# A change to a kernel

A Trainium2 kernel in raw Bass. Each change is traced through the code before it is run; then its result is given, and at the end why.

## The inputs

The reference program's inputs, by name, type and shape:

~~~text
x: float32 [8, 256, 512]
ctx_512: float32 [8, 256, 128]
L0_attn_W_qkv: float32 [512, 4096]
L0_attn_W_z: float32 [512, 2048]
L0_attn_W_b: float32 [512, 16]
L0_attn_W_a: float32 [512, 16]
L0_attn_conv_w: float32 [4096, 4]
L0_attn_dt_bias: float32 [16]
L0_attn_A_log: float32 [16]
L0_attn_norm_weight: float32 [128]
L0_attn_W_out: float32 [2048, 512]
L0_xattn_Wc: float32 [512, 512]
L0_xattn_bc: float32 [512]
L0_ffn_w_gate: float32 [2048, 512]
L0_ffn_w_up: float32 [2048, 512]
L0_ffn_w_down: float32 [512, 2048]
~~~

## The kernel

This version passes the check below. Parts that the changes do not touch are left out, as marked.

~~~python
from contextlib import ExitStack
import concourse.bass as bass
from concourse import mybir
F32 = mybir.dt.float32
F32R = mybir.dt.float32r
F16 = mybir.dt.float16
BF16 = mybir.dt.bfloat16
F8 = mybir.dt.float8e4
I32 = mybir.dt.int32
ALU = mybir.AluOpType
ACT = mybir.ActivationFunctionType
AX_X = mybir.AxisListType.X
P = 128
B, T, D = 8, 256, 512
KT = D // P
TT = B * T // P
HK, HV, DK = 8, 16, 128
# ... lines 18 to 23 stand in the diff
HALVES = (slice(0, H), slice(H, P))
LN_EPS = 1e-5
EPS = 1e-6
# ... lines 27 to 32 left out
def clear_semaphores(nc, first, last):
    with nc.Block() as block:
        @block.vector
        def _(dve):
# ... lines 37 to 43 stand in the diff
    sh.ident, sh.neg_half = ident, neg_half
    sh.ident16 = keep("ident16", [P, P], F16)
    sh.ones = keep("ones", [P, P], F32)
    sh.mask_ge = keep("mask_ge", [P, P], F32)
    sh.mask_gt = keep("mask_gt", [P, P], F32)
    sh.mask_lt = keep("mask_lt", [P, P], F32)
    sh.ones_r = keep("ones_r", [P, P], F32R)
    sh.mask_lt_r = keep("mask_lt_r", [P, P], F32R)
    sh.join_mask = keep("join_mask", [P, LEVELS, H], F16)
    sh.xn_hi = keep("xn_hi", [P, KT, B * T], F32R)
    sh.xn_lo = keep("xn_lo", [P, KT, B * T], F32R)
# ... lines 55 to 60 stand in the diff
        def ps(name, shape, dt):
            return st.enter_context(nc.psum_tensor(name, shape, dt))
        def sem(name):
            return st.enter_context(nc.semaphore(name))
        x_sb = sb("x_sb", [P, TT, D], F32)
        w_ba = sb("w_ba", [P, KT, 2 * HV], F32)
        conv_raw = sb("conv_raw", [P, 4 * HK, TAPS], F32)
# ... lines 68 to 91 left out
        ps_t = [ps(f"ps_t{i}", [P, D], F32) for i in range(2)]
# ... lines 93 to 95 left out
        ps_tail = ps("ps_tail", [P, TT * HV], F32)
        x_in, small_in = [sem(f"x_in{k}") for k in range(2)], sem("small_in")
        const, consts_done = sem("const"), sem("consts_done")
# ... lines 99 to 105 stand in the diff
            @block.sync
            def _(sp):
                def load(i, k):
                    sp.dma_start(x_sb[:, bass.ds(2 * i + k, 1), :], x.rearrange("b (k p) d -> p (b k) d", p=P)[
                        :, bass.ds(2 * i + k, 1), :]).then_inc(x_in[k], 16)
                for k in range(2):
# ... lines 112 to 117 stand in the diff
                        load(i, k)
                sp.dma_start(conv_raw[:, :, :], conv_w.rearrange("(n p) j -> p n j", p=P)).then_inc(small_in, 16)
# ... lines 120 to 125 stand in the diff
                    for k in range(2):
                        pool.wait_ge(ln_var, 2 * i + k + 1)
                        pool.tensor_tensor(rstd[:, odd, k:k + 1], var_eps[:, odd, k:k + 1], sh.neg_half[:, 0:1],
                                           ALU.pow).then_inc(rstd_done, 1)
                def low_part(i, odd):
                    for k in range(2):
                        pool.wait_ge(hi_done, 2 * i + k + 1)
# ... lines 133 to 138 stand in the diff
                pool.affine_select(out=sh.mask_ge[:, :], in_=sh.ones[:, :], compare_op=ALU.is_ge, fill=0.0, base=0,
                                   pattern=[[1, P]], channel_multiplier=-1).then_inc(const, 1)
                pool.wait_ge(const, 3)
                pool.affine_select(out=sh.ident[:, :], in_=sh.mask_ge[:, :], compare_op=ALU.is_ge, fill=0.0, base=0,
                                   pattern=[[-1, P]], channel_multiplier=1).then_inc(consts_done, 1)
                pool.sem_inc(lo_done, BEFORE)
# ... lines 145 to 181 left out
            def _(dve):
# ... lines 183 to 195 left out
                def normalise(i, odd):
                    for k in range(2):
# ... lines 198 to 200 left out
                        dve.tensor_scalar(xn[:, k, :], x_sb[:, bass.ds(2 * i + k, 1), :].rearrange("p a d -> p (a d)"),
                                          moments[:, odd, k, 0:1], rstd[:, odd, k:k + 1],
                                          ALU.subtract, ALU.mult).then_inc(xn_done, 1)
                def high_part(i, odd):
                    for k in range(2):
# ... lines 206 to 211 stand in the diff
                normalise(0, 0)
                with dve.Fori(1, R // 2) as j:
# ... lines 214 to 216 left out
                        high_part(2 * j + odd - 2, odd)
                normalise(R - 1, 1)
# ... lines 219 to 226 stand in the diff
                dve.wait_ge(gate_act, 1)
                dve.tensor_tensor(y[:, :, :], ps_ba[:, :, HV:], bcast(bias_row[:, :], 1, TT), ALU.add).then_inc(gate_dve, 1)
                dve.wait_ge(gate_act, 3)
                dve.tensor_scalar(beta[:, :, :], beta[:, :, :], 0.5, 0.5, ALU.mult, ALU.add).then_inc(gate_dve, 1)
                dve.tensor_scalar(u[:, :, :], ya[:, :, :], 1.0, None, ALU.add).then_inc(gate_dve, 1)
                dve.wait_ge(gate_dve, 3)
                dve.tensor_scalar(um1[:, :, :], u[:, :, :], -1.0, None, ALU.add).then_inc(gate_dve, 1)
                dve.wait_ge(gate_dve, 4)
                dve.tensor_scalar(is0[:, :, :], um1[:, :, :], 0.0, None, ALU.is_equal).then_inc(gate_dve, 1)
                dve.wait_ge(gate_dve, 5)
# ... lines 237 to 242 stand in the diff
                dve.wait_ge(gate_dve, 8)
                dve.tensor_tensor(ln_u[:, :, :], ln_u[:, :, :], is0[:, :, :], ALU.add).then_inc(gate_dve, 1)
# ... lines 245 to 247 left out
                dve.scalar_tensor_tensor(out=y[:, :, :], in0=y[:, :, :], scalar=0.0, in1=ln_u[:, :, :],
                                         op0=ALU.max, op1=ALU.add).then_inc(gate_dve, 1)
                dve.wait_ge(gate_dve, 11)
# ... lines 251 to 260 stand in the diff
                dve.wait_ge(gate_dve, 17)
                for k in range(2):
                    for at, src in ((2 * k, beta), (6, e_tail) if k == 0 else (4, e_cum), (8 + 2 * k, g_hi[:, :, :].bitcast(F32)),
# ... lines 264 to 269 stand in the diff
                    for k in range(2):
                        pe.wait_ge(xn_done, 2 * i + k + 1)
                        if not isinstance(i, int) or i:
                            pe.wait_ge(xt_done, 2 * i)
                        for c in range(KT):
                            last = pe.transpose(ps_t[k][:, c * P:(c + 1) * P], xn[:, k, c * P:(c + 1) * P], sh.ident[:, :])
# ... lines 276 to 291 left out
                transposes(R - 1)
                for i in (R - 2, R - 1):
                    gate_products(i, i % 2)
                pe.wait_ge(ba_done, R + BEFORE)
# ... lines 296 to 306 stand in the diff
                    for k in range(2):
                        act.wait_ge(transposed, 2 * i + k + 1)
                        act.wait_ge(lo_done, 2 * i - 2 + BEFORE)
                        act.wait_ge(ba_ps, i - 1 + BEFORE)
                        act.activation(xn_t[:, odd, k, :], ps_t[k][:, :], ACT.Copy).then_inc(xt_done, 1)
# ... lines 312 to 317 stand in the diff
                    for odd in range(2):
                        copy_turned(2 * j + odd - 1, 1 - odd)
                        copy_gates(2 * j + odd - 2, odd)
# ... lines 321 to 326 stand in the diff
                act.activation(ya[:, :, :], y[:, :, :], ACT.Abs).then_inc(gate_act, 1)
# ... lines 328 to 338 stand in the diff
    with ExitStack() as st:
        def sb(name, shape, dt):
            return st.enter_context(nc.sbuf_tensor(name, shape, dt))
        def sem(name):
            return st.enter_context(nc.semaphore(name))
# ... lines 344 to 364 stand in the diff
        gate = sb("gate", [P, 2, 4], F32)
        gate_off = sb("gate_off", [P, 2, 4], F32)
# ... lines 367 to 378 left out
        g_cols = sb("g_cols", [P, 2, 8], F32)
# ... lines 380 to 384 left out
        inv_r = [sb(f"inv_r{s}", [P, 4, P], F32R) for s in S]
# ... lines 386 to 395 left out
        proj = [st.enter_context(nc.psum_tensor(f"proj{i}", [P, N2], F32)) for i in range(2)]
# ... lines 397 to 399 left out
        w_in = [sem(f"w_in{i}") for i in range(RAW)]
        w_hi_done, w_lo_done = sem("w_hi_done"), sem("w_lo_done")
        proj_ps = sem("proj_ps")
        proj_ev = sem("proj_ev")
        conv, taps_done = sem("conv"), sem("taps_done")
        th_done, silu_done = sem("th_done"), sem("silu_done")
        sq_done, ss_ps, ss_done, len_done = sem("sq_done"), sem("ss_ps"), sem("ss_done"), sem("len_done")
        inv_done, eps_done = sem("inv_done"), sem("eps_done")
        z_th_done, z_done = sem("z_th_done"), sem("z_done")
        gate_done, cols_done = sem("gate_done"), sem("cols_done")
# ... lines 410 to 413 left out
        kk_ps, qk_ps, d_ps, mask_done = two("kk_ps"), two("qk_ps"), two("d_ps"), two("mask_done")
        kk_done, qk_done, kk_off_done, qk_off_done = two("kk_done"), two("qk_done"), two("kk_off_done"), two("qk_off_done")
        decay_done, a_done, half_done, ia_done = two("decay_done"), two("a_done"), two("half_done"), two("ia_done")
        low_done, quarter_go = two("low_done"), sem("quarter_go")
        v_ps, v_done, x0_done, t0_ps = two("v_ps"), two("v_done"), two("x0_done"), two("t0_ps")
        r_ps, r_done, x_ps, x_done, t_ps, t_done = (two("r_ps"), two("r_done"), two("x_ps"), two("x_done"), two("t_ps"),
                                                    two("t_done"))
        w_ps, w0_done, aw_ps, res_done, w_done = two("w_ps"), two("w0_done"), two("aw_ps"), two("res_done"), two("w_done")
        wd_done, yz_ps, v2_done, vr_done, off_done = (two("wd_done"), two("yz_ps"), two("v2_done"), two("vr_done"),
# ... lines 423 to 476 stand in the diff
                        sp.wait_ge(out_done[s], n + 1)
                        sp.dma_start(out_t[bass.ds(n, 1), s, :, :].rearrange("a p c -> p (a c)"),
                                     o_out[s][:, :, :].rearrange("p e t -> p (e t)")).then_inc(out_dma[s], 16)
# ... lines 480 to 492 stand in the diff
                for n in (STEPS, STEPS + 1):
                    store(n)
                for s in S:
                    sp.wait_ge(out_dma[s], 16 * (STEPS + 2 + FIRST))
            @block.tensor
            def _(pe):
                def project(n, g, p, first, last):
                    tok = bass.ds(N2 * p, N2)
                    for part in range(first, last):
                        j, k = part // KT, part % KT
                        if k == 0:
# ... lines 504 to 508 left out
                            else:
                                pe.wait_ge(proj_ev, TILES * n + j - 1)
                        cols = slice(P * j, P * j + P)
                        out = proj[j % 2][:, :]
                        pe.matmul(out, w_lo[:, k, cols], sh.xn_hi[:, k, tok], start=(k == 0), stop=False)
                        pe.matmul(out, w_hi[:, k, cols], sh.xn_lo[:, k, tok], start=False, stop=False)
                        product = pe.matmul(out, w_hi[:, k, cols], sh.xn_hi[:, k, tok], start=False, stop=(k == KT - 1))
# ... lines 516 to 526 stand in the diff
                              stop=True).then_inc(d_ps[s], 1)
                def scores(n):
                    k = qkv[:, 1, :]
                    blocks = [(slice(T * s, T * s + P), slice(T * s + P, T * s + T), slice(T * s, T * s + T)) for s in S]
# ... lines 531 to 541 left out
                def values(n):
                    for s in S:
                        pe.wait_ge(kk_off_done[s], n + 1)
                        pe.wait_ge(silu_done, 3 * n + 1)
                        for hb in range(4):
                            k, e = hb // 2, hb % 2
                            at = T * s + P * k
# ... lines 549 to 652 left out
                def step(n, g, p):
# ... lines 654 to 698 left out
                    if projects:
                        decay_sums(n + 1, 0, n + 1)
                    for s in S:
                        correct(n, 1, s)
                    if projects:
                        decay_sums(n + 1, 1, n + 1)
# ... lines 705 to 712 stand in the diff
                for s in S:
                    to_channels(STEPS + 1, s, False)
            @block.scalar
            def _(act):
                def tile_copy(n, j):
                    act.wait_ge(proj_ps, TILES * n + j + 1)
                    src = proj[j % 2][:, :]
                    if j < 4:
                        by_batch = src.rearrange("p (b t) -> p b t", b=2)
                        act.wait_ge(conv, CONVS * n + FIRST)
                        act.activation(conv_in[:, j, :, TAPS - 1:], by_batch, ACT.Copy)
                        act.wait_ge(*((qk_ps[1], n + 1) if j < 2 else (v_ps[1], n + 1)))
                        act.activation(qkv[:, j, :].rearrange("p (b t) -> p b t", b=2), by_batch, ACT.Copy,
                                       scale=taps[:, j, TAPS - 1:]).then_inc(proj_ev, 1)
                    else:
                        act.wait_ge(z_done, n + 1 + FIRST)
                        act.activation(z_raw[:, j - 4, :], src, ACT.Copy).then_inc(proj_ev, 1)
                def split(g, j):
                    act.wait_ge(w_in[j % RAW], 16 * (TILES // RAW * g + j // RAW + 1))
# ... lines 732 to 740 stand in the diff
                                                      scale=g_cols[:, s, 4 * i + hb:4 * i + hb + 1])
                        last.then_inc(mask_done[s], 1)
                def squares(n):
                    for s in S:
                        act.wait_ge(o0_done[s], n + FIRST)
# ... lines 746 to 750 left out
                def step(n, project, this_g, next_g):
# ... lines 752 to 768 left out
                    def value_copies(s):
# ... lines 770 to 772 left out
                        for k in range(2):
                            last = act.activation(v[s][:, 2 * k:2 * k + 2, :], bank_a[s][:, 2 * k:2 * k + 2, :], ACT.Copy,
                                                  scale=k_len[:, 2 * s + k:2 * s + k + 1])
# ... lines 776 to 834 left out
                    for s in S:
                        for e in range(2):
                            last = act.activation(o_off[s][:, e, :], bank_b[s][:, 2 + e, :], ACT.Copy,
                                                  scale=gate_off[:, s, e:e + 1])
                        last.then_inc(off_done[s], 1)
                    w_copy(1)
                    if project:
                        tile_copy(n, 5)
                        act.wait_ge(proj_ev, TILES * n + TILES)
                        act.activation(z_th[:, :, :], z_raw[:, :, :], ACT.Tanh, scale=0.5).then_inc(z_th_done, 1)
# ... lines 845 to 855 stand in the diff
                step(STEPS, False, None, None)
                squares(STEPS + 1)
            @block.vector
            def _(dve):
                def tap(n, j, k):
                    at = 2 * k + j if j < 2 else CONVS // 4 * j + k
# ... lines 862 to 868 left out
                def silu(n, i):
                    tiles, places = (slice(2, 4), slice(0, 2)) if i == 0 else (slice(i - 1, i), slice(i - 1, i))
                    dve.wait_ge(th_done, 2 * n + (1 if i == 0 else 2))
                    dve.scalar_tensor_tensor(out=qkv[:, tiles, :], in0=th[:, places, :], scalar=1.0, in1=qkv[:, tiles, :],
                                             op0=ALU.add, op1=ALU.mult).then_inc(silu_done, 1)
                def split(j, count):
                    dve.wait_ge(w_hi_done, count)
                    cols = slice(P * j, P * j + P)
                    dve.tensor_tensor(w_lo[:, :, cols], w_raw[j % RAW][:, :, :], w_hi[:, :, cols].bitcast(F32),
                                      ALU.subtract).then_inc(w_lo_done, 1)
# ... lines 879 to 899 left out
                def key_gate(n):
                    dve.wait_ge(ss_done, n)
                    dve.reciprocal(k_inv[:, :], sumsq[:, 4:8]).then_inc(inv_done, 1)
                    dve.wait_ge(inv_done, n)
                    dve.tensor_tensor(gate[:, :, :].rearrange("p s (k e) -> p s k e", k=2),
                                      sh.gates[:, bass.ds(2 * n, 2), 0:4].rearrange("p s (k e) -> p s k e", k=2),
                                      bcast(k_inv[:, :].rearrange("p (s k) -> p s k", k=2), 3, 2),
                                      ALU.mult).then_inc(gate_done, 1)
                def off_gate(n):
                    for s in S:
                        dve.wait_ge(off_done[s], n)
                        dve.wait_ge(ovar[s], n)
                    dve.tensor_copy(gate_off[:, :, 0:2], sh.gates[:, bass.ds(2 * n, 2), 4:6])
                    dve.tensor_tensor(gate_off[:, :, 2:4], sh.gates[:, bass.ds(2 * n, 2), 6:8],
                                      bcast(k_inv[:, :].rearrange("p (s k) -> p s k", k=2)[:, :, 0], 2, 2),
                                      ALU.mult).then_inc(gate_done, 1)
                    dve.tensor_copy(q_eps_last[:, :], q_eps[:, :]).then_inc(eps_done, 1)
                    dve.wait_ge(eps_done, 2 * n - 1)
                    dve.tensor_scalar(q_eps[:, :], sumsq[:, 0:4], float(DK) * EPS, None, ALU.mult).then_inc(eps_done, 1)
                def head_taps(g):
                    dve.wait_ge(conv, CONVS * PAIRS * g + FIRST)
                    by_kind = sh.conv_half[:, 0:2 * HK, :].rearrange("p (a h) j -> p a h j", a=2)
                    dve.tensor_copy(taps[:, 0:2, :], by_kind[:, :, g, :])
                    dve.tensor_copy(taps[:, 2:4, :], sh.conv_half[:, 2 * HK + 2 * g:2 * HK + 2 * g + 2, :]).then_inc(taps_done, 1)
                def step(n, project, this_g, next_g):
# ... lines 925 to 1038 left out
                    if project:
                        off_gate(n + 1)
                    if next_g is not None:
                        head_taps(next_g)
                    for s in S:
                        dve.wait_ge(o_ps[s], 2 * n + 2)
# ... lines 1045 to 1055 stand in the diff
                step(STEPS, False, None, None)
                for s in S:
                    dve.wait_ge(ovar[s], STEPS + 1)
                dve.wait_ge(eps_done, 2 * STEPS)
# ... lines 1060 to 1064 left out
            def _(pool):
# ... lines 1066 to 1073 left out
                def step(n, project):
                    normalise(n)
                    for s in S:
                        pool.wait_ge(a_done[s], n + 1)
                        pool.tensor_tensor(ia_t[s][:, :, :], a_t[s][:, :, :], bcast(sh.ident[:, :], 1, 4),
                                           ALU.add).then_inc(ia_done[s], 1)
                    if project:
                        pool.wait_ge(ss_done, n + 1)
# ... lines 1082 to 1090 stand in the diff
def attend(nc, ident, neg_half, x, ctx_in, out_t, W_out, Wc, bc, w_gate, w_up, w_down, x2_dram, xq_dram, wq_dram):
    HEADS, GROUPS, HD = 16, 4, 32
    PER = HEADS // GROUPS
# ... lines 1094 to 1101 left out
    RAW = 3
    CHUNKS = 6
    with ExitStack() as st:
        def sb(name, shape, dt):
            return st.enter_context(nc.sbuf_tensor(name, shape, dt))
        def sem(name):
            return st.enter_context(nc.semaphore(name))
# ... lines 1109 to 1164 left out
        ps_t = st.enter_context(nc.psum_tensor("ps_c", [P, D], F32))
# ... lines 1166 to 1175 left out
        t_ps, q_done, s_ps, max_done, exp_done = two("t1_ps"), two("q_done"), two("s_ps"), two("max_done"), two("exp_done")
# ... lines 1177 to 1192 left out
        with nc.Block() as block:
# ... lines 1194 to 1313 left out
            def _(pe):
                PIECES = 4 * KE // 2
                def project(b, first, last):
                    for piece in range(first, last):
                        u, e, i = piece // KE, piece // (KE // 2) % 2, piece % (KE // 2)
                        if isinstance(b, int) and b == 0 and e == 0:
                            pe.wait_ge(wo_lo_done, 2 * i + 2)
                        if i == 0:
                            pe.wait_ge(o_lo_done[e], 2 * b + u + 1)
                            if e == 0:
                                pe.wait_ge(x1_done[1 - u], b + u)
                        for g in (2 * i, 2 * i + 1):
                            k = 2 * g + e
                            begin, end = e == 0 and g == 0, e == 1 and g == KE - 1
                            pe.matmul(ps_y[:, :], o_lo[e][:, g, :], wo_hi[:, k, :], start=begin, stop=False)
                            pe.matmul(ps_y[:, :], o_hi[e][:, g, :], wo_lo[:, k, :], start=False, stop=False)
                            product = pe.matmul(ps_y[:, :], o_hi[e][:, g, :], wo_hi[:, k, :], start=False, stop=end)
                        if i == KE // 2 - 1:
                            product.then_inc(y_ps[u] if e else o_used, 1)
# ... lines 1333 to 1401 left out
                AHEAD = KE // 2
# ... lines 1403 to 1464 left out
                def split(b, u, e):
                    act.wait_ge(o_in[e], 16 * (2 * b + u + 1))
                    act.wait_ge(*((y_ps[1 - u], b + u) if e else (o_used, 2 * b + u)))
                    act.activation(o_hi[e][:, :, :], o_raw[e][:, :, :], ACT.Copy).then_inc(o_hi_done[e], 1)
# ... lines 1469 to 1581 left out
                def split(b, u, e):
                    dve.wait_ge(o_hi_done[e], 2 * b + u + 1)
                    dve.tensor_tensor(o_lo[e][:, :, :], o_raw[e][:, :, :], o_hi[e][:, :, :].bitcast(F32),
                                      ALU.subtract).then_inc(o_lo_done[e], 1)
# ... lines 1586 to 1862 left out
def feed_forward(nc, ident_f32, x2_dram, xq_dram, wq_dram, out):
    I = 4 * D
# ... lines 1865 to 1867 left out
    HALF = KI // 2
# ... lines 1869 to 1872 left out
    with ExitStack() as st:
        def sb(name, shape, dt):
            return st.enter_context(nc.sbuf_tensor(name, shape, dt))
        def sem(name):
            return st.enter_context(nc.semaphore(name))
        def two(name):
            return [sem(f"{name}{u}") for u in U]
        ident = sb("ident_b", [P, P], BF16)
# ... lines 1881 to 1905 left out
        g_ps, silu_done, in_done = sem("g_ps"), sem("gsilu_done"), sem("in_done")
        i_blocks, i8_done, iq_done = sem("i_blocks"), [two(f"i8_done{u}") for u in U], sem("iq_done")
        iq_ps, iqt_done = two("iq_ps"), two("iqt_done")
        d_ps, y_done = sem("dn_ps"), sem("y_done")
# ... lines 1910 to 1926 left out
        with nc.Block() as block:
# ... lines 1928 to 2041 left out
                def silu(m, u, c):
                    n = 2 * m + u
                    act.wait_ge(g_ps, CH * n + c + 1)
                    if c >= 2 or not isinstance(n, int) or n:
                        act.wait_ge(in_done, CH * n + c - 1)
                    act.activation(g_silu[c % 2][:, :], ps_g[c % 2][:, :], ACT.Silu).then_inc(silu_done, 1)
# ... lines 2048 to 2077 left out
            def _(dve):
# ... lines 2079 to 2111 left out
                def slot(m, u, this, last, following):
                    for c in range(CH):
                        if this:
                            if isinstance(m, int) and 2 * m + u == 0:
                                for b in (2 * c, 2 * c + 1):
                                    dve.wait_ge(wt_ps[1], b + 1)
                                    cols = slice(I + 2 * P * b, I + 2 * P * b + 2 * P)
# ... lines 2119 to 2133 left out
            def _(pool):
# ... lines 2135 to 2144 left out
def decoder(nc, x, ctx_512, W_qkv, W_z, W_b, W_a, conv_w, dt_bias, A_log, norm_weight, W_out, Wc, bc, w_gate, w_up, w_down,
            out):
    out_t = nc.dram_tensor("out_t", [STEPS + 2, 2, P, 2 * T], F32, kind="Internal").ap()
    x2_dram = nc.dram_tensor("x2_dram", [TT, P, D], F32, kind="Internal").ap()
    xq_dram = nc.dram_tensor("xq_dram", [TT, P, D], BF16, kind="Internal").ap()
    wq_dram = nc.dram_tensor("wq_dram", [6 * B, P, D], BF16, kind="Internal").ap()
    with ExitStack() as always:
# ... lines 2152 to 2158 stand in the diff
        feed_forward(nc, ident, x2_dram, xq_dram, wq_dram, out)
_INS = ["x", "ctx_512", "L0_attn_W_qkv", "L0_attn_W_z", "L0_attn_W_b", "L0_attn_W_a", "L0_attn_conv_w", "L0_attn_dt_bias",
        "L0_attn_A_log", "L0_attn_norm_weight", "L0_attn_W_out", "L0_xattn_Wc", "L0_xattn_bc", "L0_ffn_w_gate",
        "L0_ffn_w_up", "L0_ffn_w_down"]
_OUTS = [((B, T, D), "float32")]
# ... lines 2164 to 2180 left out
~~~

## The check

Each version is built for the chip and then run in the instruction-level simulator with its race detector on. The run must end, and the outputs must be finite and agree with the reference within bounds. A version can fail by a data race, a semaphore race, a deadlock, NaN or inf, wrong values, a read of memory that it has not written, or a refusal by the build. The simulator fills memory that was never written with NaN and refuses most reads of bytes that still belong to an earlier tile.

## Change 1, to the kernel above

~~~diff
--- before.py
+++ after.py
@@ -18,6 +18,7 @@
 PAIRS = B // 2
 STEPS = HK * PAIRS
 W_COLS = 6 * P
+RAW_TILES = 3
 TAPS = 4
 LEVELS = 6
 H = P // 2
@@ -37,7 +38,10 @@
             dve.sem_clear(range(first.num, last.num + 1))
 class Shared:
     pass
-def prepare(nc, ctx, ident, neg_half, x, W_b, W_a, conv_w, dt_bias, A_log, norm_weight):
+def weight_columns(W_qkv, W_z, j):
+    return ((W_qkv, P, 0), (W_qkv, P, HK * DK), (W_qkv, 2 * P, 2 * HK * DK), (W_qkv, 2 * P, 2 * HK * DK + P),
+            (W_z, 2 * P, 0), (W_z, 2 * P, P))[j]
+def prepare(nc, ctx, ident, neg_half, x, W_qkv, W_z, W_b, W_a, conv_w, dt_bias, A_log, norm_weight):
     sh = Shared()
     def keep(name, shape, dt):
         return ctx.enter_context(nc.sbuf_tensor(name, shape, dt))
@@ -55,6 +59,15 @@
     sh.conv_half = keep("conv_half", [P, 4 * HK, TAPS], F32)
     sh.norm_half = keep("norm_half", [P, 1], F32)
     sh.gates = keep("gates", [P, 2 * (STEPS + 1), 16], F32)
+    sh.w_raw = [keep(f"w_raw{i}", [P, KT, P], F32) for i in range(RAW_TILES)]
+    sh.w_hi = keep("w_hi", [P, KT, W_COLS], F32R)
+    sh.w_lo = keep("w_lo", [P, KT, W_COLS], F32R)
+    sh.taps = keep("taps", [P, 4, TAPS], F32)
+    sh.conv_in = keep("conv_in", [P, 4, 2, T + TAPS - 1], F32)
+    sh.qkv = keep("qkv", [P, 4, 2 * T], F32)
+    sh.th = keep("th", [P, 2, 2 * T], F32)
+    sh.z_raw = keep("z_raw", [P, 2, 2 * T], F32)
+    sh.sumsq = keep("sumsq", [P, 8], F32)
     with ExitStack() as st:
         def sb(name, shape, dt):
             return st.enter_context(nc.sbuf_tensor(name, shape, dt))
@@ -99,7 +112,13 @@
         stat, ln_var, rstd_done, xn_done = sem("stat"), sem("ln_var"), sem("rstd_done"), sem("xn_done")
         transposed, xt_done, hi_done, lo_done = sem("transposed"), sem("xt_done"), sem("hi_done"), sem("lo_done")
         ba_ps, ba_done, ba_turned = sem("ba_ps"), sem("ba_done"), sem("ba_turned")
+        w_in = [sem(f"first_w_in{i}") for i in range(RAW_TILES)]
+        w_hi_done, w_lo_done, pad_done, taps_done = sem("first_w_hi"), sem("first_w_lo"), sem("pad_done"), sem("first_taps")
+        proj_ps, proj_ev, conv = sem("first_proj_ps"), sem("first_proj_ev"), sem("first_conv")
+        th_done, silu_done, sq_done, ss_ps = sem("first_th"), sem("first_silu"), sem("first_sq"), sem("first_ss")
         gate_act, gate_dve, cum_ps = sem("gate_act"), sem("gate_dve"), sem("cum_ps")
+        TILES = W_COLS // P
+        N2 = 2 * T
         R = TT // 2
         BEFORE = 2
         with nc.Block() as block:
@@ -112,6 +131,12 @@
                     load(0, k)
                 sp.dma_start(w_ba[:, :, 0:HV], W_b.rearrange("(k p) h -> p k h", p=P)).then_inc(small_in, 16)
                 sp.dma_start(w_ba[:, :, HV:], W_a.rearrange("(k p) h -> p k h", p=P)).then_inc(small_in, 16)
+                def load_tile(j):
+                    src, _, at = weight_columns(W_qkv, W_z, j)
+                    if j >= RAW_TILES:
+                        sp.wait_ge(w_lo_done, j - RAW_TILES + 1)
+                    sp.dma_start(sh.w_raw[j % RAW_TILES][:, :, :], src.rearrange("(k p) c -> p k c", p=P)[:, :, at:at + P]
+                                 ).then_inc(w_in[j % RAW_TILES], 16)
                 with sp.Fori(1, R) as i:
                     for k in range(2):
                         sp.wait_ge(x_in[k], 16 * i)
@@ -120,6 +145,8 @@
                 sp.dma_start(norm_raw[:, :], norm_weight.rearrange("(p a) -> p a", a=1)).then_inc(small_in, 16)
                 sp.dma_start(bias_row[:, :], dt_bias.partition_broadcast(P)).then_inc(small_in, 16)
                 sp.dma_start(alog_row[:, :], A_log.partition_broadcast(P)).then_inc(small_in, 16)
+                for j in range(TILES):
+                    load_tile(j)
             @block.gpsimd
             def _(pool):
                 def rsqrt(i, odd):
@@ -133,6 +160,7 @@
                         tok = bass.ds((2 * i + k) * P, P)
                         pool.tensor_tensor(sh.xn_lo[:, :, tok], xn_t[:, odd, k, :].rearrange("p (k t) -> p k t", k=KT),
                                            sh.xn_hi[:, :, tok].bitcast(F32), ALU.subtract).then_inc(lo_done, 1)
+                pool.memset(sh.conv_in[:, :, :, 0:TAPS - 1], 0.0).then_inc(pad_done, 1)
                 pool.memset(sh.ones[:, :], 1.0).then_inc(const, 1)
                 pool.memset(sh.neg_half[:, :], -0.5).then_inc(const, 1)
                 pool.wait_ge(const, 2)
@@ -206,6 +234,24 @@
                         dve.wait_ge(xt_done, 2 * i + k + 1)
                         dve.tensor_copy(sh.xn_hi[:, :, bass.ds((2 * i + k) * P, P)],
                                         xn_t[:, odd, k, :].rearrange("p (k t) -> p k t", k=KT)).then_inc(hi_done, 1)
+                def split(j):
+                    dve.wait_ge(w_hi_done, j + 1)
+                    cols = slice(P * j, P * j + P)
+                    dve.tensor_tensor(sh.w_lo[:, :, cols], sh.w_raw[j % RAW_TILES][:, :, :], sh.w_hi[:, :, cols].bitcast(F32),
+                                      ALU.subtract).then_inc(w_lo_done, 1)
+                def convolve(j):
+                    moved = sh.qkv[:, j, :].rearrange("p (b t) -> p b t", b=2)
+                    dve.wait_ge(proj_ev, j + 1)
+                    dve.wait_ge(pad_done, 1)
+                    for k in range(TAPS - 1):
+                        if k:
+                            dve.wait_ge(conv, (TAPS - 1) * j + k)
+                        dve.scalar_tensor_tensor(out=moved, in0=sh.conv_in[:, j, :, k:k + T], scalar=sh.taps[:, j, k:k + 1],
+                                                 in1=moved, op0=ALU.mult, op1=ALU.add).then_inc(conv, 1)
+                def silu(j):
+                    dve.wait_ge(th_done, 1)
+                    dve.scalar_tensor_tensor(out=sh.qkv[:, j, :], in0=sh.th[:, j, :], scalar=1.0, in1=sh.qkv[:, j, :],
+                                             op0=ALU.add, op1=ALU.mult).then_inc(silu_done, 1)
                 dve.memset(sh.gates[:, 0:2, :], 0.0)
                 variance(0, 0)
                 variance(1, 1)
@@ -219,8 +265,16 @@
                 for i in (R - 2, R - 1):
                     high_part(i, i % 2)
                 dve.wait_ge(small_in, 96)
-                dve.tensor_scalar(sh.conv_half[:, :, :], conv_raw[:, :, :], 0.5, None, ALU.mult)
+                dve.tensor_scalar(sh.conv_half[:, :, :], conv_raw[:, :, :], 0.5, None, ALU.mult).then_inc(taps_done, 1)
                 dve.tensor_scalar(sh.norm_half[:, :], norm_raw[:, :], 0.5, None, ALU.mult)
+                split(0)
+                split(1)
+                dve.wait_ge(taps_done, 1)
+                by_kind = sh.conv_half[:, 0:2 * HK, :].rearrange("p (a h) j -> p a h j", a=2)
+                dve.tensor_copy(sh.taps[:, 0:2, :], by_kind[:, :, 0, :])
+                dve.tensor_copy(sh.taps[:, 2:4, :], sh.conv_half[:, 2 * HK:2 * HK + 2, :]).then_inc(taps_done, 1)
+                dve.wait_ge(taps_done, 2)
+                split(2)
                 dve.wait_ge(consts_done, 2)
                 dve.tensor_copy(sh.ones_r[:, :], sh.ones[:, :])
                 dve.tensor_copy(sh.mask_lt_r[:, :], sh.mask_lt[:, :])
@@ -237,6 +291,7 @@
                 dve.tensor_tensor(um1[:, :, :], um1[:, :, :], is0[:, :, :], ALU.add).then_inc(gate_dve, 1)
                 dve.wait_ge(gate_dve, 6)
                 dve.reciprocal(um1[:, :, :], um1[:, :, :]).then_inc(gate_dve, 1)
+                split(3)
                 dve.wait_ge(gate_act, 5)
                 dve.wait_ge(gate_dve, 7)
                 dve.tensor_tensor(ln_u[:, :, :], ln_u[:, :, :], um1[:, :, :], ALU.mult).then_inc(gate_dve, 1)
@@ -251,10 +306,14 @@
                 dve.tensor_tensor(g[:, :, :], y[:, :, :], bcast(e_alog[:, :], 1, TT), ALU.mult).then_inc(gate_dve, 1)
                 dve.wait_ge(gate_dve, 12)
                 dve.tensor_scalar(g[:, :, :], g[:, :, :], -1.0, -MAX_DECAY, ALU.mult, ALU.max).then_inc(gate_dve, 1)
+                split(4)
+                convolve(0)
                 dve.wait_ge(gate_dve, 13)
                 dve.tensor_copy(g_hi[:, :, :], g[:, :, :]).then_inc(gate_dve, 1)
                 dve.wait_ge(gate_dve, 14)
                 dve.tensor_tensor(g_lo[:, :, :], g[:, :, :], g_hi[:, :, :].bitcast(F32), ALU.subtract).then_inc(gate_dve, 1)
+                split(5)
+                convolve(1)
                 dve.wait_ge(gate_act, 7)
                 dve.tensor_tensor(e_tail[:, :, :], e_tail[:, :, :], beta[:, :, :], ALU.mult).then_inc(gate_dve, 1)
                 dve.tensor_scalar(e_cum[:, :, :], e_cum[:, :, :], -1.0, None, ALU.mult).then_inc(gate_dve, 1)
@@ -264,6 +323,12 @@
                                     (12 + 2 * k, g_lo)):
                         dve.tensor_copy(sh.gates[:, 2:, at:at + 2].rearrange("p (h b) e -> p h b e", b=B),
                                         src[:, :, :].rearrange("p (b k) (h e) -> p k h b e", k=2, e=2)[:, k, :, :, :])
+                for j in range(2):
+                    silu(j)
+                for j in range(2, 4):
+                    convolve(j)
+                dve.wait_ge(ss_ps, 1)
+                dve.tensor_scalar(sh.sumsq[:, :], ps_t[0][:, 0:8], EPS, None, ALU.add)
             @block.tensor
             def _(pe):
                 def transposes(i):
@@ -296,11 +361,36 @@
                 for t in range(TT):
                     last = pe.transpose(ps_ba[:, t, :], ba_t[:, t, :], sh.ident[0:2 * HV, 0:2 * HV])
                 last.then_inc(ba_turned, 1)
+                def project(j):
+                    pe.wait_ge(w_lo_done, j + 1)
+                    if j < 2:
+                        pe.wait_ge(xt_done, 2 * R)
+                        pe.wait_ge(lo_done, 4 + BEFORE)
+                        pe.wait_ge(hi_done, 4)
+                    else:
+                        pe.wait_ge(proj_ev, j - 1)
+                    cols = slice(P * j, P * j + P)
+                    for k in range(KT):
+                        pe.matmul(ps_t[j % 2][:, :], sh.w_lo[:, k, cols], sh.xn_hi[:, k, 0:N2], start=(k == 0), stop=False)
+                        pe.matmul(ps_t[j % 2][:, :], sh.w_hi[:, k, cols], sh.xn_lo[:, k, 0:N2], start=False, stop=False)
+                        last = pe.matmul(ps_t[j % 2][:, :], sh.w_hi[:, k, cols], sh.xn_hi[:, k, 0:N2], start=False,
+                                         stop=(k == KT - 1))
+                    last.then_inc(proj_ps, 1)
+                for j in range(3):
+                    project(j)
                 pe.wait_ge(consts_done, 2)
                 pe.wait_ge(gate_dve, 13)
                 pe.matmul(ps_cum[:, :], sh.mask_ge[:, :], g[:, :, :].rearrange("p t h -> p (t h)"), start=True, stop=True)
                 pe.matmul(ps_tail[:, :], sh.mask_lt[:, :], g[:, :, :].rearrange("p t h -> p (t h)"), start=True,
                           stop=True).then_inc(cum_ps, 1)
+                for j in range(3, TILES):
+                    project(j)
+                pe.wait_ge(sq_done, 1)
+                pe.wait_ge(proj_ev, TILES - 1)
+                for c in range(8):
+                    last = pe.matmul(ps_t[0][:, c:c + 1], sh.th[:, c // 4, P * (c % 4):P * (c % 4) + P], sh.ones[:, 0:1],
+                                     start=True, stop=True)
+                last.then_inc(ss_ps, 1)
             @block.scalar
             def _(act):
                 def copy_turned(i, odd):
@@ -312,6 +402,20 @@
                 def copy_gates(i, odd):
                     act.wait_ge(ba_ps, i + 1 + BEFORE)
                     act.activation(ba_t[:, bass.ds(2 * i, 2), :], ps_bat[odd][:, :, :], ACT.Copy).then_inc(ba_done, 1)
+                def split(j):
+                    act.wait_ge(w_in[j % RAW_TILES], 16 * (j // RAW_TILES + 1))
+                    act.activation(sh.w_hi[:, :, P * j:P * j + P], sh.w_raw[j % RAW_TILES][:, :, :],
+                                   ACT.Copy).then_inc(w_hi_done, 1)
+                def tile_copy(j):
+                    act.wait_ge(proj_ps, j + 1)
+                    if j < 4:
+                        by_batch = ps_t[j % 2][:, :].rearrange("p (b t) -> p b t", b=2)
+                        act.wait_ge(taps_done, 2)
+                        act.activation(sh.conv_in[:, j, :, TAPS - 1:], by_batch, ACT.Copy)
+                        act.activation(sh.qkv[:, j, :].rearrange("p (b t) -> p b t", b=2), by_batch, ACT.Copy,
+                                       scale=sh.taps[:, j, TAPS - 1:]).then_inc(proj_ev, 1)
+                    else:
+                        act.activation(sh.z_raw[:, j - 4, :], ps_t[j % 2][:, :], ACT.Copy).then_inc(proj_ev, 1)
                 act.sem_inc(ba_done, BEFORE)
                 copy_turned(0, 0)
                 with act.Fori(1, R // 2) as j:
@@ -321,6 +425,7 @@
                 copy_turned(R - 1, 1)
                 for i in (R - 2, R - 1):
                     copy_gates(i, i % 2)
+                    split(i - R + 2)
                 act.wait_ge(ba_turned, 1)
                 act.activation(beta[:, :, :], ps_ba[:, :, 0:HV], ACT.Tanh, scale=0.5).then_inc(gate_act, 1)
                 act.wait_ge(gate_dve, 1)
@@ -328,11 +433,24 @@
                 act.wait_ge(gate_act, 2)
                 act.activation(ya[:, :, :], ya[:, :, :], ACT.Exp, scale=-1.0).then_inc(gate_act, 1)
                 act.activation(e_alog[:, :], alog_row[:, :], ACT.Exp).then_inc(gate_act, 1)
+                split(2)
                 act.wait_ge(gate_dve, 3)
                 act.activation(ln_u[:, :, :], u[:, :, :], ACT.Ln).then_inc(gate_act, 1)
+                split(3)
+                for j in range(2):
+                    tile_copy(j)
+                    split(4 + j)
+                tile_copy(2)
                 act.wait_ge(cum_ps, 1)
                 act.activation(e_cum[:, :, :].rearrange("p t h -> p (t h)"), ps_cum[:, :], ACT.Exp).then_inc(gate_act, 1)
                 act.activation(e_tail[:, :, :].rearrange("p t h -> p (t h)"), ps_tail[:, :], ACT.Exp).then_inc(gate_act, 1)
+                tile_copy(3)
+                act.wait_ge(conv, 2 * (TAPS - 1))
+                act.activation(sh.th[:, :, :], sh.qkv[:, 0:2, :], ACT.Tanh).then_inc(th_done, 1)
+                tile_copy(4)
+                act.wait_ge(silu_done, 2)
+                act.activation(sh.th[:, :, :], sh.qkv[:, 0:2, :], ACT.Square).then_inc(sq_done, 1)
+                tile_copy(5)
         clear_semaphores(nc, x_in[0], cum_ps)
     return sh
 def delta_rule(nc, sh, W_qkv, W_z, out_t):
@@ -344,21 +462,13 @@
         N2 = 2 * T
         S = range(2)
         TILES = W_COLS // P
-        RAW = 3
+        RAW = RAW_TILES
         CONVS = 4 * (TAPS - 1)
         FIRST = 1
-        LATE = 4
-        w_raw = [sb(f"w_raw{i}", [P, KT, P], F32) for i in range(RAW)]
-        w_hi = sb("w_hi", [P, KT, W_COLS], F32R)
-        w_lo = sb("w_lo", [P, KT, W_COLS], F32R)
-        taps = sb("taps", [P, 4, TAPS], F32)
-        conv_in = sb("conv_in", [P, 4, 2, T + TAPS - 1], F32)
-        qkv = sb("qkv", [P, 4, N2], F32)
-        th = sb("th", [P, 2, N2], F32)
-        z_raw = sb("z_raw", [P, 2, N2], F32)
+        w_raw, w_hi, w_lo, taps, conv_in, qkv, th, z_raw, sumsq = (sh.w_raw, sh.w_hi, sh.w_lo, sh.taps, sh.conv_in, sh.qkv,
+                                                                   sh.th, sh.z_raw, sh.sumsq)
         z_th = sb("z_th", [P, 2, N2], F32)
         z_silu = sb("z_silu", [P, 2, N2], F32)
-        sumsq = sb("sumsq", [P, 8], F32)
         k_inv = sb("k_inv", [P, 4], F32)
         k_len = sb("k_len", [P, 4], F32)
         pos_half = sb("pos_half", [P, 4], F32)
@@ -423,54 +533,54 @@
                                                       two("off_done"))
         o_ps, o0_done, o1_done, oss_done, ovar = two("o_ps"), two("o0_done"), two("o1_done"), two("oss_done"), two("ovar")
         opow, on_done, ot_ps, out_done, out_dma = two("opow"), two("on_done"), two("ot_ps"), two("out_done"), two("out_dma")
+        once = (sq_done, ss_done, taps_done, *kk_ps, *qk_ps, *d_ps, *mask_done, *kk_done, *qk_done, *kk_off_done, *qk_off_done,
+                *decay_done, *a_done, *half_done, *low_done, *v_ps, *v_done, *x0_done, *t0_ps, *wd_done, *yz_ps, *v2_done,
+                *vr_done, *off_done, *oss_done, *ovar, *opow, *on_done, *ot_ps, *out_done, len_done, z_th_done)
+        twice = (ss_ps, z_done, th_done, *ia_done, *w0_done, *aw_ps, *w_done, *o_ps, *o0_done, *o1_done)
         with nc.Block() as zero:
             @zero.sync
             def _(sp):
-                for j in range(RAW):
-                    sp.dma_start(w_raw[j][:, :, :], W_qkv.rearrange("(k p) c -> p k c", p=P)[
-                        :, :, HK * DK * j:HK * DK * j + P]).then_inc(w_in[j], 16)
                 for s in S:
-                    sp.sem_inc(out_dma[s], 16 * FIRST)
+                    sp.sem_inc(out_dma[s], 16 * (1 + FIRST))
+                for i in range(RAW):
+                    sp.sem_inc(w_in[i], 16 * TILES // RAW)
             @zero.tensor
             def _(pe):
-                pe.sem_inc(ss_ps, FIRST)
+                for done in (w_hi_done, w_lo_done, proj_ps, proj_ev):
+                    pe.sem_inc(done, TILES)
+                for s in S:
+                    for done in (r_ps, r_done, x_ps, x_done, t_done):
+                        pe.sem_inc(done[s], LEVELS)
+                    pe.sem_inc(t_ps[s], LEVELS - 1)
+                    pe.sem_inc(w_ps[s], 4)
+                    pe.sem_inc(res_done[s], 2 + FIRST)
             @zero.scalar
             def _(act):
-                for s in S:
-                    act.sem_inc(o0_done[s], FIRST)
-                act.sem_inc(z_th_done, FIRST)
+                for done in once:
+                    act.sem_inc(done, 1)
             @zero.gpsimd
             def _(pool):
-                pool.memset(qkv[:, :, :], 0.0)
                 pool.memset(z_silu[:, :, :], 0.0)
-                pool.memset(k_len[:, :], 1.0)
                 pool.memset(pos_half[:, :], 0.5)
-                for s in S:
-                    pool.memset(o[s][:, :, :], 0.0)
-                    pool.memset(inv_r[s][:, :, :].bitcast(F32), 0.0)
-                for done in (z_done, len_done, *ia_done):
-                    pool.sem_inc(done, FIRST)
+                pool.memset(o[0][:, :, :], 0.0)
+                pool.memset(inv_r[0][:, :, :].bitcast(F32), 0.0)
+                for done in twice:
+                    pool.sem_inc(done, 2)
             @zero.vector
             def _(dve):
-                dve.memset(conv_in[:, :, :, :], 0.0)
-                for z in (z_raw, z_th):
-                    dve.memset(z[:, :, :], 0.0)
-                dve.memset(gate[:, :, :], 0.0)
-                dve.memset(gate_off[:, :, :], 0.0)
+                dve.memset(o[1][:, :, :], 0.0)
+                dve.memset(inv_r[1][:, :, :].bitcast(F32), 0.0)
                 dve.memset(q_eps[:, :], 1.0)
                 dve.memset(q_eps_last[:, :], 1.0)
-                dve.memset(g_cols[:, :, :], 0.0)
-                for done in (conv, *o1_done, *res_done):
-                    dve.sem_inc(done, FIRST)
+                dve.sem_inc(conv, CONVS + FIRST)
+                dve.sem_inc(silu_done, 3)
         with nc.Block() as block:
             @block.sync
             def _(sp):
                 def load_tile(g, ahead, to, j):
-                    src, width, at = ((W_qkv, P, 0), (W_qkv, P, HK * DK), (W_qkv, 2 * P, 2 * HK * DK),
-                                      (W_qkv, 2 * P, 2 * HK * DK + P), (W_z, 2 * P, 0), (W_z, 2 * P, P))[j]
+                    src, width, at = weight_columns(W_qkv, W_z, j)
                     columns = src.rearrange("(k p) c -> p k c", p=P)[:, :, bass.ds(width * g + width * ahead + at, P)]
-                    if j >= RAW or not (isinstance(to, int) and to == 0):
-                        sp.wait_ge(w_lo_done, TILES * to + j - RAW + 1)
+                    sp.wait_ge(w_lo_done, TILES * to + j - RAW + 1)
                     sp.dma_start(w_raw[j % RAW][:, :, :], columns).then_inc(w_in[j % RAW], 16)
                 def store(n):
                     for s in S:
@@ -480,13 +590,12 @@
                 def key_head(g, ahead):
                     for j in range(RAW):
                         load_tile(g, ahead, g + 1, j)
-                    with sp.Fori(0, PAIRS) as p:
+                    with sp.Fori(1 if isinstance(g, int) and g == 0 else 0, PAIRS) as p:
                         store(PAIRS * g + p)
                     for j in range(RAW, TILES):
                         load_tile(g, ahead, g + 1, j)
-                for j in range(RAW, TILES):
-                    load_tile(0, 0, 0, j)
-                with sp.Fori(0, HK - 1) as g:
+                key_head(0, 1)
+                with sp.Fori(1, HK - 1) as g:
                     key_head(g, 1)
                 with sp.Fori(0, PAIRS) as p:
                     store(PAIRS * (HK - 1) + p)
@@ -516,11 +625,10 @@
                         if k == KT - 1:
                             product.then_inc(proj_ps, 1)
                 def decay_sums(n, s, squares_read):
-                    if squares_read is not None:
-                        if s == 0:
-                            pe.wait_ge(ss_done, squares_read)
-                        else:
-                            pe.wait_ge(proj_ev, TILES * n)
+                    if s == 0:
+                        pe.wait_ge(ss_done, squares_read)
+                    else:
+                        pe.wait_ge(proj_ev, TILES * n)
                     pe.wait_ge(mask_done[s], n + 1)
                     pe.matmul(proj[s][:, :], sh.mask_lt_r[:, :], g_mask[s][:, 1, :, :], start=True, stop=False)
                     pe.matmul(proj[s][:, :], sh.mask_lt_r[:, :], g_mask[s][:, 0, :, :], start=False,
@@ -705,8 +813,10 @@
                     for s in S:
                         outputs(n, 1, s)
                 for s in S:
-                    decay_sums(0, s, None)
-                with pe.Fori(0, HK) as g:
+                    decay_sums(1, s, 1)
+                with pe.Fori(1, PAIRS) as p:
+                    step(p, 0, p)
+                with pe.Fori(1, HK) as g:
                     with pe.Fori(0, PAIRS) as p:
                         step(PAIRS * g + p, g, p)
                 step(STEPS, None, None)
@@ -732,9 +842,8 @@
                     act.activation(w_hi[:, :, P * j:P * j + P], w_raw[j % RAW][:, :, :], ACT.Copy).then_inc(w_hi_done, 1)
                 def mask_gates(n, copied):
                     for s in S:
-                        if copied is not None:
-                            act.wait_ge(cols_done, copied)
-                            act.wait_ge(d_ps[s], copied)
+                        act.wait_ge(cols_done, copied)
+                        act.wait_ge(d_ps[s], copied)
                         for i in range(2):
                             for hb in range(4):
                                 last = act.activation(g_mask[s][:, i, hb, :], sh.mask_ge[:, :], ACT.Copy,
@@ -845,11 +954,11 @@
                     for s in S:
                         act.wait_ge(o_ps[s], 2 * n + 1)
                         act.activation(o[s][:, 0:2, :], bank_a[s][:, 0:2, :], ACT.Copy).then_inc(o0_done[s], 1)
-                for j in range(LATE):
-                    split(0, j)
-                mask_gates(0, None)
+                mask_gates(1, 1)
+                act.activation(z_th[:, :, :], z_raw[:, :, :], ACT.Tanh, scale=0.5).then_inc(z_th_done, 1)
                 for g in range(HK):
-                    step(PAIRS * g, True, g, None)
+                    if g:
+                        step(PAIRS * g, True, g, None)
                     with act.Fori(1, PAIRS - 1) as p:
                         step(PAIRS * g + p, True, None, None)
                     step(PAIRS * g + PAIRS - 1, True, None, g + 1 if g + 1 < HK else None)
@@ -1045,11 +1154,12 @@
                         dve.wait_ge(off_done[s], n + 1)
                         dve.tensor_tensor(o[s][:, 2:4, :], bank_c[s][:, 0:2, :], o_off[s][:, :, :],
                                           ALU.subtract).then_inc(o1_done[s], 1)
-                for j in range(LATE):
-                    split(j, j + 1)
-                head_taps(0)
+                dve.tensor_copy(g_cols[:, :, :], sh.gates[:, 2:4, 8:16]).then_inc(cols_done, 1)
+                key_gate(1)
+                off_gate(1)
                 for g in range(HK):
-                    step(PAIRS * g, True, g, None)
+                    if g:
+                        step(PAIRS * g, True, g, None)
                     with dve.Fori(1, PAIRS - 1) as p:
                         step(PAIRS * g + p, True, None, None)
                     step(PAIRS * g + PAIRS - 1, True, None, g + 1 if g + 1 < HK else None)
@@ -1082,9 +1192,9 @@
                         for s in S:
                             pool.wait_ge(v_done[s], n + 1)
                         pool.tensor_tensor(k_len[:, :], sumsq[:, 4:8], pos_half[:, :], ALU.pow).then_inc(len_done, 1)
-                with pool.Fori(0, HK) as g:
-                    with pool.Fori(0, PAIRS) as p:
-                        step(PAIRS * g + p, True)
+                pool.tensor_tensor(k_len[:, :], sumsq[:, 4:8], pos_half[:, :], ALU.pow).then_inc(len_done, 1)
+                with pool.Fori(1, STEPS) as n:
+                    step(n, True)
                 step(STEPS, False)
                 normalise(STEPS + 1)
         clear_semaphores(nc, w_in[0], out_dma[1])
@@ -2152,7 +2262,7 @@
         ident = always.enter_context(nc.sbuf_tensor("ident", [P, P], F32))
         neg_half = always.enter_context(nc.sbuf_tensor("neg_half", [P, 8], F32))
         with ExitStack() as first:
-            sh = prepare(nc, first, ident, neg_half, x, W_b, W_a, conv_w, dt_bias, A_log, norm_weight)
+            sh = prepare(nc, first, ident, neg_half, x, W_qkv, W_z, W_b, W_a, conv_w, dt_bias, A_log, norm_weight)
             delta_rule(nc, sh, W_qkv, W_z, out_t)
         attend(nc, ident, neg_half, x, ctx_512, out_t, W_out, Wc, bc, w_gate, w_up, w_down, x2_dram, xq_dram,
                wq_dram)
~~~

### Trace

1. The hunks in order.
 - Constants: `RAW_TILES = 3`; `weight_columns`; `prepare` takes `W_qkv` and `W_z`.
 - `Shared` gains `w_raw`, `w_hi`, `w_lo`, `taps`, `conv_in`, `qkv`, `th`, `z_raw`, `sumsq`, moved out of `delta_rule`.
 - `prepare` gains semaphores `first_w_in*`, `first_w_hi`, `first_w_lo`, `pad_done`, `first_taps`, `first_proj_ps`, `first_proj_ev`, `first_conv`, `first_th`, `first_silu`, `first_sq`, `first_ss`.
 - Sync queue: six weight tile loads. Pool: a memset of the `conv_in` padding.
 - Vector: `split(0..5)`, `taps`, `convolve(0..3)`, `silu(0..1)`, `sumsq`.
 - Tensor: `project(0..5)` into `ps_t[0]`/`ps_t[1]`, then eight column sums into `ps_t[0]`.
 - Scalar: `split(0..5)`, `tile_copy(0..5)`, Tanh and Square into `th`.
 - `delta_rule`: old allocations and memsets removed, semaphores seeded as if step 0 had run, loops start at step 1. `decoder` passes the weights.

2. Weight loads. `load_tile(j)` waits `w_lo_done >= j - 2` for j = 3, 4, 5, then fills `w_raw[j % 3]`. Tiles 0, 1, 2 need no wait. Tile 3 overwrites slot 0 after `w_lo_done` is 1, that is, after vector `split(0)` has read slot 0; scalar's read preceded it through `w_hi_done`. Each `w_in[i]` gets two DMAs, and the second follows the first's consumption, so the waits for 16 and 32 are unambiguous. The slots close.

3. First products. `project(0)` waits `w_lo_done >= 1`, `xt_done >= 2 * R`, `lo_done >= 4 + BEFORE` and `hi_done >= 4`. R = 16 / 2 = 8, so `xt_done` 16 means every copy out of `ps_t` is complete. `lo_done` 6 is the seed of 2 plus four token tiles, which are 512 tokens and equal `0:N2`. Operands and banks for j = 0 and 1 are ordered. Tile j >= 2 reuses bank j % 2 after `proj_ev >= j - 1`, the evacuation of tile j - 2. This closes.

4. Vector start. `conv_half` now increments `taps_done` to 1. Then come `split(0)`, `split(1)`, the wait for 1, two copies into `sh.taps` with the second raising `taps_done` to 2, the wait for 2, and `split(2)`. The producer of `conv_half` is waited for before its reads. The `taps` bytes close.

5. Does each `split` on vector find its `w_hi_done`? Vector `split(j)` begins `dve.wait_ge(w_hi_done, j + 1)`. The only increment in `prepare` is scalar's `split(j)`, which ends `.then_inc(w_hi_done, 1)`; the name there is new, so no unchanged line of the function can raise it.
 Scalar's order is: in `for i in (R - 2, R - 1)`, `copy_gates(6, 0)`, `split(0)`, `copy_gates(7, 1)`, `split(1)`. After that `w_hi_done` is 2. Vector `split(0)` needs 1 and `split(1)` needs 2, and both pass. Vector `split(2)` needs 3.

6. Where does the third increment stand on scalar? After `split(1)` the queue reads: `act.wait_ge(ba_turned, 1)`; `beta` Tanh, raising `gate_act` to 1; `act.wait_ge(gate_dve, 1)`; `ya` Abs, raising `gate_act` to 2; the wait for 2; `ya` Exp (3); `e_alog` Exp (4); only then `split(2)`. So `w_hi_done` = 3 requires `gate_dve >= 1` first.

7. Where does `gate_dve` first rise? On vector, after `split(2)` come `dve.wait_ge(consts_done, 2)`, the copies to `ones_r` and `mask_lt_r`, `dve.wait_ge(gate_act, 1)`, and then `dve.tensor_tensor(y[:, :, :], ps_ba[:, :, HV:], ...).then_inc(gate_dve, 1)`.
 Could an earlier or seeded increment exist? The count answers: y is 1, `beta` is 2, `u` is 3, and the next line waits `gate_dve >= 3` before reading `u`; `um1` is 4 and is followed by a wait for 4. A seed would break the meaning of these waits. The hunk holding `split(2)` ends at the `mask_lt_r` copy, and the `gate_act` wait follows it directly, so no line is hidden between them.

8. The cycle, with values. Vector stands at `w_hi_done >= 3` with the value 2. Scalar stands at `gate_dve >= 1` with the value 0. The wait is in the vector queue ahead of the y instruction, and the queue proceeds in program order, so y is not issued. Scalar's `split(2)` lies behind its own wait. Neither value can change.
 Could another engine free them? Sync can load tiles 3 and 4 once `w_lo_done` is 2, then waits for 3. Tensor completes `project(0)` and `project(1)`, then `project(2)` waits `w_lo_done >= 3`. Pool raises neither semaphore in any printed line. All depend on the same pair.

9. Correction to a possible escape: is the order of `split(2)` schedule dependent? It is not. Raw queues have no scheduler, both instructions are unconditional, and no data value enters. The hang is on every run.

10. Remaining places, briefly. Column sums: eight `start=True` matmuls into different columns of `ps_t[0]`. The Trainium skill's PSUM page says `first_mm` clears bits over the bank and not data, so finished columns survive; `proj_ev >= 5` orders them after tile 4's copy. This closes.
 `conv_in` padding: `pad_done` is waited for before `convolve` reads columns 0 to 2. Scalar writes from column 3. This closes.
 `sh.th`: Square overwrites the tanh values after `silu_done >= 2`, once both readers have finished. This closes.
 `delta_rule` seeds: `w_in[i]` gets 16 * 6 // 3 = 32, `conv` gets 12 + 1, and `silu_done` gets 3, matching one finished step. Several users of the other seeds are left out. These places lie behind the hang.

11. Forecast. The only fault found is the circular wait between vector's early `split(2)` and scalar's late `split(2)`, through `gate_dve` and `w_hi_done`. The accesses reached before it are ordered by steps 2 to 4. The run should stop inside the first block of `prepare` with vector, scalar, tensor and sync all waiting.

Verdict before the run: it deadlocks (chance of passing: 2 in 100).

### Result

The version deadlocked.

~~~text
DeadlockException: Deadlock detected!
simulate(): machine quiescent with 23 timeline(s) still parked — deadlock:
  core 0 I-105: parked on SemWait { wait: SyncWait { sync_type: semaphore, id: 120, ant_name: Some("first_w_lo"), wait_mode: sem_ge_imm, wait_value: Some(3), wait_reg: None }, receive_overhead_ns: 0 }
  core 0 I-458: parked on SemWait { wait: SyncWait { sync_type: semaphore, id: 119, ant_name: Some("first_w_hi"), wait_mode: sem_ge_imm, wait_value: Some(3), wait_reg: None }, receive_overhead_ns: 7 }
  core 0 I-698: parked on SemWait { wait: SyncWait { sync_type: semaphore, id: 120, ant_name: Some("first_w_lo"), wait_mode: sem_ge_imm, wait_value: Some(3), wait_reg: None }, receive_overhead_ns: 12 }
[cut]
~~~

## Trying a fix

Steps 5 to 8 found this fault. I-458 is parked on `first_w_hi` for 3, the wait of vector `split(2)`; I-105 and I-698 are parked on `first_w_lo` for 3, fitting `load_tile(5)` and `project(2)`. The list is cut. Scalar's `split(2)` must precede its `gate_dve` wait.

~~~diff
--- before.py
+++ after.py
@@ -427,4 +427,5 @@
                     copy_gates(i, i % 2)
                     split(i - R + 2)
+                split(2)
                 act.wait_ge(ba_turned, 1)
                 act.activation(beta[:, :, :], ps_ba[:, :, 0:HV], ACT.Tanh, scale=0.5).then_inc(gate_act, 1)
@@ -434,5 +435,4 @@
                 act.activation(ya[:, :, :], ya[:, :, :], ACT.Exp, scale=-1.0).then_inc(gate_act, 1)
                 act.activation(e_alog[:, :], alog_row[:, :], ACT.Exp).then_inc(gate_act, 1)
-                split(2)
                 act.wait_ge(gate_dve, 3)
                 act.activation(ln_u[:, :, :], u[:, :, :], ACT.Ln).then_inc(gate_act, 1)
~~~

Tile 2 is loaded into its own slot with no wait, so scalar's early `split(2)` needs only `w_in[2]` at 16 and gives `w_hi_done` 3 before any gate wait. Vector then reaches y. The later splits, tile copies, products and the `cum_ps` exchange form no second cycle in the printed lines. The risk is the seeded start of `delta_rule` at step 1, hidden until now: a count, or a buffer that only step 0 wrote, in left-out lines. Chance of passing: 74 in 100.

The patched version passed the check.

The run confirms that no deadlock, race or wrong value remains in the simulator; the patched version was not run on a chip. The patch cures the cycle and keeps the whole change. It adds one order: Scalar's `beta` Tanh now stands behind `split(2)` and so behind the load of tile 2. "must precede" is too strong: Vector's `split(2)` could instead move behind the `y` instruction. The forecast's risk in left-out lines was a guess, and no failure came of it.

## Why change 1 failed

The rule comes from the code: a wait holds everything behind it on its queue, so two queues hang when each one's increment stands behind its wait for the other. Before the change `prepare` had no weight splits, and in the printed gate code the waits between Vector and Scalar were only those on `gate_act` and `gate_dve`. A chip would hang as well (not run): the Trainium skill's page on debugging hangs lists an unsatisfiable set of semaphore waits as a cause of hangs.

The trace in hindsight. The forecast of the trace was right. Steps 5 to 8 decided it, and their counts hold when recounted.

Step 10 rested partly on left-out lines for the `delta_rule` seeds, and said so; the patched version, which keeps those seeds, passed, and that bears them out for the simulator. The same pass bears out the ordering that steps 2 to 4 found for the accesses ahead of the hang, since it keeps those lines.

To carry over. When a change threads a new producer and consumer chain through two engine queues that already hand results back and forth, write both queues side by side and check that the increment that each new wait needs does not stand behind a wait that only an instruction behind the new wait can satisfy, directly or through further queues.
